# A change to a kernel

A Trainium2 kernel in Tile for eight cores. Each change is traced through the code before it is run; then its result is given, and at the end why.

## The inputs

From the reference program:

~~~python
kernel_name = 'mk_prb_d1_jaxref_r8_d39e0a'
~~~

The reference program's inputs, by name, type and shape, before any split over the cores:

~~~text
L0_attn_x: bfloat16 [4, 1024, 128]
L0_attn_w_qkv: bfloat16 [384, 128]
L0_attn_w_proj: bfloat16 [128, 128]
L0_attn_b_proj: bfloat16 [128]
L0_attn_rpe_q_table: bfloat16 [16, 8, 63]
L0_attn_rpe_k_table: bfloat16 [16, 8, 63]
L0_attn_rpe_v_table: bfloat16 [16, 63, 8]
L0_ffn_gate_w: bfloat16 [64, 128]
L0_ffn_gate_b: bfloat16 [64]
L0_ffn_w1: bfloat16 [64, 88, 128]
L0_ffn_w2: bfloat16 [64, 128, 88]
L0_ffn_w3: bfloat16 [64, 88, 128]
L0_ffn_ws1: bfloat16 [176, 128]
L0_ffn_ws2: bfloat16 [128, 176]
L0_ffn_ws3: bfloat16 [176, 128]
~~~

## The kernel

This version passes the check below. Parts that the changes do not touch are left out, as marked.

~~~python
import numpy as np
import concourse.bass as bass
import concourse.tile as tile
from concourse import mybir
BF = mybir.dt.bfloat16
F32 = mybir.dt.float32
I32 = mybir.dt.int32
U32 = mybir.dt.uint32
ACTF = mybir.ActivationFunctionType
ALU = mybir.AluOpType
AX = mybir.AxisListType
SCALE = 8 ** -0.5
EPS = 1e-5
GROUPS = [list(range(8))]
SAFE = 70.0 ** 2 / 3.0
def input_shard_spec():
    eight = ("core_a", "core_b", "hbm")
    return {
        "L0_ffn_w1": (eight, None, None),
        "L0_ffn_w2": (eight, None, None),
        "L0_ffn_w3": (eight, None, None),
    }
def units_of_bank(b):
    if b == 0:
        return [(J, J, 1, 128 * J, 0) for J in range(4)]
    if b == 1:
        return [(J, J - 1, 1, 128 * (J - 1), 0) for J in range(1, 5)]
    if b == 2:
        return [(0, 1, 1, 0, 1), (1, 2, 1, 128, 1), (2, 3, 1, 256, 1), (0, 3, 1, 384, 1)]
    if b == 3:
        return [(0, 2, 1, 0, 1), (1, 3, 1, 128, 1), (2, 0, 1, 256, 0), (3, 1, 1, 384, 0)]
    if b == 4:
        return [(3, 0, 1, 0, 0), (4, 0, 3, 128, 0)]
    return [(b, 0, 4, 0, 0)]
VIDX = {(0, J): J for J in range(8)}
VIDX.update({(1, J): 8 + J for J in range(3)})
def kernel(tc, ins, outs):
    nc = tc.nc
    V, S, G, T, Y = nc.vector, nc.scalar, nc.gpsimd, nc.tensor, nc.sync
# ... lines 40 to 43 left out
    def mm(o, l, r, start=False):
        T.matmul(o, lhsT=l, rhs=r, start=start, stop=True, skip_group_check=True)
    def view(t, offset, dims):
        a = t[:]
        return bass.AP(a.tensor, offset, [list(a.ap[0])] + [list(d) for d in dims])
    def flat(t):
        return t[:].rearrange("p a b -> p (a b)")
    with (
# ... lines 52 to 57 left out
        tc.tile_pool(name="dram", bufs=1, space=bass.MemoryType.DRAM) as D,
    ):
        def bank(shape=(128, 512), name="bk"):
            return PM.tile(list(shape), F32, name=name, tag="m")
        xt = C.tile([128, 8, 128], BF, name="xt")
        Y.dma_start(out=xt[:, 0:4], in_=x[bass.ds(pid * 512, 512), :].rearrange("(p t) c -> p t c", t=4))
        S.dma_start(out=xt[:, 4:8], in_=x[bass.ds((pid // 2) * 1024 + (1 - half) * 512, 512), :].rearrange("(p t) c -> p t c", t=4))
        wqkv = C.tile([128, 3, 128], BF, name="wqkv")
        Y.dma_start(out=wqkv[:], in_=ins["L0_attn_w_qkv"][:, :].rearrange("(a p) c -> p a c", p=128))
        rk_in = C.tile([128, 63], BF, name="rk_in")
        S.dma_start(out=rk_in[:], in_=ins["L0_attn_rpe_k_table"][:, :, :].rearrange("h d m -> (h d) m"))
        rq_in = C.tile([128, 63], BF, name="rq_in")
        Y.dma_start(out=rq_in[:], in_=ins["L0_attn_rpe_q_table"][:, :, :].rearrange("h d m -> (h d) m"))
        rv_ap = ins["L0_attn_rpe_v_table"][:, :, :]
        rvn = C.tile([1, 2, 128], BF, name="rvn")
        for j in range(2):
            Y.dma_start(out=rvn[:, j].rearrange("p (h d) -> p h d", d=8), in_=rv_ap[:, 62 * j, :][None])
        rv_in = C.tile([16, 63, 8], BF, name="rv_in")
        Y.dma_start(out=rv_in[:], in_=rv_ap)
        gw_in = C.tile([64, 128], BF, name="gw_in")
        Y.dma_start(out=gw_in[:], in_=ins["L0_ffn_gate_w"][:, :])
        gb = C.tile([128, 64], BF, name="gb")
        Y.dma_start(out=gb[:], in_=ins["L0_ffn_gate_b"][None, :].to_broadcast([128, 64]))
        wp_in = C.tile([128, 128], BF, name="wp_in")
        bp_in = C.tile([1, 128], BF, name="bp_in")
        ws1_in = C.tile([88, 2, 128], BF, name="ws1_in")
        ws3_in = C.tile([88, 2, 128], BF, name="ws3_in")
        ws2_in = C.tile([128, 176], BF, name="ws2_in")
        w1_in = C.tile([88, 8, 128], BF, name="w1_in")
        w3_in = C.tile([88, 8, 128], BF, name="w3_in")
        w2_in = C.tile([128, 8, 88], BF, name="w2_in")
        def late_loads():
            Y.dma_start(out=wp_in[:], in_=ins["L0_attn_w_proj"][:, :])
            Y.dma_start(out=bp_in[:], in_=ins["L0_attn_b_proj"][None, :])
            Y.dma_start(out=ws1_in[:], in_=ins["L0_ffn_ws1"][:, :].rearrange("(a p) c -> p a c", p=88))
            Y.dma_start(out=ws3_in[:], in_=ins["L0_ffn_ws3"][:, :].rearrange("(a p) c -> p a c", p=88))
            Y.dma_start(out=ws2_in[:], in_=ins["L0_ffn_ws2"][:, :])
            Y.dma_start(out=w1_in[:], in_=ins["L0_ffn_w1"][:, :, :].rearrange("e i c -> i e c"))
            Y.dma_start(out=w3_in[:], in_=ins["L0_ffn_w3"][:, :, :].rearrange("e i c -> i e c"))
            Y.dma_start(out=w2_in[:], in_=ins["L0_ffn_w2"][:, :, :].rearrange("e d i -> d e i"))
        def iota(shape, pattern, base, cm, name, dt=F32):
            t_ = C.tile(shape, dt, name=name)
            G.iota(t_[:], pattern, base=base, channel_multiplier=cm, allow_small_or_imprecise_dtypes=True)
            return t_
        def zero(t, eng=None):
            a = t[:]
            if len(a.shape) == 3:
                a = a.rearrange("p a b -> p (a b)")
            elif len(a.shape) == 4:
                a = a.rearrange("p a b c -> p (a b c)")
            (eng or G).memset(a.bitcast(U32), 0)
        warm = C.tile([128, 512], BF, name="warm")
        G.memset(warm[:].bitcast(U32), 0)
        def dummies(n):
            pw = bank()
            for _ in range(n):
                mm(pw[:], warm[:, 0:128], warm[:], start=True)
# ... lines 115 to 119 left out
        rtab = C.tile([128, 5, 32], F32, name="rtab")
# ... lines 121 to 127 left out
        vvs = C.tile([128, 11, 16, 32], BF, name="vv")
# ... lines 129 to 131 left out
        tq_p = C.tile([128, 320], BF, name="tq_p")
        tk_p = C.tile([128, 288], BF, name="tk_p")
# ... lines 134 to 137 left out
        kds = [C.tile([128, 4, 34, 32], BF, name=f"kd{i}") for i in range(2)]
        qds = [C.tile([128, 4, 512], BF, name=f"qd{i}") for i in range(2)]
        zero(kds[0])
        pv = PB.tile([16, 320, 8], BF, name="pv", tag="big", bufs=1)
        G.memset(pv[:].rearrange("h u d -> h (u d)").bitcast(U32), 0)
        bts = [C.tile([128, 16, 32], BF, name=f"bt{i}") for i in range(2)]
        kA, qA, tqs, tks, tvs = {}, {}, {}, {}, {}
        arr, wA = {}, {}
        PEe, DVEe = mybir.EngineType.PE, mybir.EngineType.DVE
        with tc.manual_schedule(engines={PEe, DVEe}):
            for nm in ("k", "q"):
                arr[nm] = C.tile([128, 16, 32], BF, name="arr_" + nm, tag={"k": "sG", "q": "sH"}[nm])
                zero(arr[nm], V)
            onesr = C.tile([1, 128], BF, name="onesr")
            V.memset(onesr[:], 1.0)
            ones16 = C.tile([16, 1], BF, name="ones16")
            V.memset(ones16[:], 1.0)
            odd = C.tile([128, 2], F32, name="odd")
            V.tensor_copy(odd[:, 0:1], odd_tab[:, bass.ds(pid, 1)])
            natp = C.tile([128, 1], F32, name="natp")
# ... lines 158 to 161 left out
            pint = C.tile([128, 4], I32, name="pint")
            for j, (op_, val) in enumerate(((ALU.bitwise_and, 31), (ALU.arith_shift_right, 3), (ALU.bitwise_and, 7), (ALU.bitwise_and, 63))):
                V.tensor_scalar(pint[:, j:j + 1], iopi[:], val, None, op0=op_)
            perm = C.tile([128, 128], BF, name="perm")
            V.tensor_scalar(perm[:], iof[:], natp[:], None, op0=ALU.is_equal)
            pf = C.tile([128, 4], F32, name="pf")
            V.tensor_copy(pf[:], pint[:])
            r31, pdiv8, pmod8, pmod64 = (pf[:, j:j + 1] for j in range(4))
            ident = C.tile([128, 128], BF, name="ident")
            V.tensor_scalar(ident[:], iof[:], iop[:], None, op0=ALU.is_equal)
            hm = C.tile([128, 16], F32, name="hm")
            V.tensor_scalar(hm[:], iof[:, :16], pdiv8, None, op0=ALU.is_equal)
            V.tensor_scalar(arr["k"][:, :, 0:8], iof[:].rearrange("p (h d) -> p h d", d=8), iop[:], None, op0=ALU.is_equal)
            def rsqrt(va, n, name, fill=()):
                fill = list(fill)
                def other():
                    if fill:
                        fill.pop(0)()
                yi = C.tile([128, n], I32, name=name + "_yi")
                V.tensor_scalar(yi[:], va.bitcast(I32), 1, None, op0=ALU.logical_shift_right)
                other()
                y = C.tile([128, n], F32, name=name + "_y")
                V.tensor_scalar(y[:].bitcast(I32), yi[:], -1, 0x5F3759DF, op0=ALU.mult, op1=ALU.add)
                other()
                t_ = C.tile([128, n], F32, name=name + "_t")
# ... lines 187 to 196 left out
            def norm(src, n, name, fill=()):
                st = C.tile([128, n, 6], F32, name=name + "_st")
                mv = C.tile([128, n, 2], F32, name=name + "_mv")
                for t in range(n):
                    V.bn_stats(st[:, t], src[t])
                for t in range(n):
                    V.bn_aggr(mv[:, t], st[:, t])
                va = C.tile([128, n], F32, name=name + "_va")
                V.tensor_scalar(va[:], mv[:, :, 1], EPS, None, op0=ALU.add)
                return mv, rsqrt(va[:], n, name, fill)
            rk = C.tile([128, 63], F32, name="rk")
            rq = C.tile([128, 63], F32, name="rq")
            blend = {}
            def eff1(nm, src):
                blend[nm] = C.tile([128, 63], F32, name=nm + "_t")
                V.tensor_scalar(blend[nm][:], src[:], is_even, None, op0=ALU.mult)
            def eff2(nm, src, dst):
                V.scalar_tensor_tensor(dst[:], src[:, ::-1], is_odd, blend[nm][:], op0=ALU.mult, op1=ALU.add)
            def arow(nm, row, tab, m):
                V.tensor_scalar(arr[nm][:, :, row], hm[:], tab[:, m:m + 1], SCALE, op0=ALU.mult, op1=ALU.mult)
            oh32 = C.tile([128, 32], F32, name="oh32")
            rtmp = C.tile([128, 5, 32], F32, name="rtmp")
            rowi = C.tile([128, 5], F32, name="rowi")
            fill = [
# ... lines 221 to 223 left out
                lambda: V.tensor_scalar(oh32[:], iof[:, :32], r31, None, op0=ALU.is_equal),
                lambda: V.tensor_tensor(rtmp[:], rtab[:], oh32[:].unsqueeze(1).to_broadcast([128, 5, 32]), op=ALU.mult),
            ]
            dummies(16)
            mv, rs = norm([xt[:, t] for t in range(8)], 8, "ln", fill)
            nmr = C.tile([128, 8], F32, name="nmr")
            V.scalar_tensor_tensor(nmr[:], mv[:, :, 0], -1.0, rs[:], op0=ALU.mult, op1=ALU.mult)
            xnb = C.tile([128, 1024], BF, name="xnb", tag="sA")
            for t in (4, 5, 6):
                S.activation(xnb[:, t * 128:t * 128 + 128], xt[:, t], ACTF.Identity, scale=rs[:, t:t + 1], bias=nmr[:, t:t + 1])
            for t in (7, 0, 1, 2, 3):
                V.tensor_scalar(xnb[:, t * 128:t * 128 + 128], xt[:, t], mv[:, t, 0:1], rs[:, t:t + 1], op0=ALU.subtract, op1=ALU.mult)
            V.tensor_reduce(rowi[:], rtmp[:], axis=AX.X, op=ALU.add)
            kon, qm0, qc0, qm1, qc1 = (rowi[:, j:j + 1] for j in range(5))
            wT = C.tile([128, 3, 128], BF, name="wT")
            pT = bank((128, 4, 128))
            for i in range(3):
                mm(pT[:, i], wqkv[:, i], ident[:], start=(i == 0))
            S.copy(wT[:], pT[:, 0:3])
            dummies(8)
            pA = {}
            for nm, i in (("k", 1), ("q", 0)):
                wA[nm] = C.tile([128, 512], BF, name="wA_" + nm)
                pA[nm] = bank()
                mm(pA[nm][:], wqkv[:, i], flat(arr[nm]), start=True)
                S.copy(wA[nm][:, 0:128], pA[nm][:, 0:128])
                V.tensor_copy(wA[nm][:, 128:512], pA[nm][:, 128:512])
            xnT = C.tile([128, 1024], BF, name="xnT")
# ... lines 252 to 257 left out
            def project(g, *halves):
                if halves[0]:
                    kA[g] = PB.tile([128, 1024], BF, name="kA", bufs=2)
                    qA[g] = PB.tile([128, 2, 512], BF, name="qA", bufs=2)
                for hf in halves:
                    p_ = bank()
                    mm(p_[:], wA["k"][:, g * 128:g * 128 + 128], xnT[:, hf * 512:hf * 512 + 512], start=True)
                    S.activation(kA[g][:, hf * 512:hf * 512 + 512], p_[:], ACTF.Identity, bias=kon)
                    if hf:
                        p_ = bank()
                        mm(p_[:], wA["q"][:, g * 128:g * 128 + 128], xnT[:, 0:512], start=True)
                        V.tensor_scalar(qA[g][:, 0], p_[:], qm0, qc0, op0=ALU.mult, op1=ALU.add)
                        V.tensor_scalar(qA[g][:, 1, 128:512], p_[:, 128:512], qm1, qc1, op0=ALU.mult, op1=ALU.add)
            project(0, 1, 0)
        k8_d = D.tile([8, 16, 544], BF, name="k8_d")
        q8_d = D.tile([8, 16, 512], BF, name="q8_d")
        k8 = C.tile([128, 1024], BF, name="k8", tag="sD")
        q8 = C.tile([128, 512], BF, name="q8", tag="sE")
        tq_d = D.tile([8, 16, 320], BF, name="tq_d")
        tk_d = D.tile([8, 16, 288], BF, name="tk_d")
        mask16 = C.tile([128, 512], BF, name="mask16")
        sel = C.tile([128, 32], BF, name="sel")
        def near_k():
            p_ = bank()
            mm(p_[:], wT[:, 1], xnT[:, 0:512], start=True)
            V.tensor_copy(k8[:, 0:512], p_[:])
            p_ = bank()
            mm(p_[:], wT[:, 1], xnT[:, 512:1024], start=True)
            S.copy(k8[:, 512:1024], p_[:])
            Y.dma_start(out=k8_d[:].rearrange("d h n -> h d n"), in_=k8[:, 0:544])
        def near_q():
            p_ = bank()
            mm(p_[:], wT[:, 0], xnT[:, 0:512], start=True)
            V.tensor_scalar(q8[:], p_[:], SCALE, None, op0=ALU.mult)
            Y.dma_start(out=q8_d[:].rearrange("d h n -> h d n"), in_=q8[:])
        def near_tables():
            V.tensor_scalar(tk_p[:, 127:188], rq[:, 1:62], rq[:, 0:1], SCALE, op0=ALU.subtract, op1=ALU.mult)
            V.tensor_scalar(tk_p[:, 188:286], rq[:, 62:63].to_broadcast([128, 98]), rq[:, 0:1], SCALE, op0=ALU.subtract, op1=ALU.mult)
            V.tensor_scalar(tk_p[:, 0:30], rq[:, 32:62], rq[:, 62:63], SCALE, op0=ALU.subtract, op1=ALU.mult)
            Y.dma_start(out=tk_d[:].rearrange("d h u -> h d u"), in_=tk_p[:])
            V.tensor_scalar(tq_p[:, 97:158], rk[:, 1:62], rk[:, 62:63], None, op0=ALU.subtract)
            V.tensor_scalar(tq_p[:, 0:97], rk[:, 0:1].to_broadcast([128, 97]), rk[:, 62:63], None, op0=ALU.subtract)
            V.tensor_scalar(tq_p[:, 287:317], rk[:, 1:31], rk[:, 0:1], None, op0=ALU.subtract)
            Y.dma_start(out=tq_d[:].rearrange("d h u -> h d u"), in_=tq_p[:])
            l15 = C.tile([128, 1], F32, name="l15")
            V.tensor_scalar(l15[:], pdiv8, -1.0, 15.0, op0=ALU.mult, op1=ALU.add)
            V.tensor_scalar(mask16[:], io16[:], l15[:], None, op0=ALU.is_equal)
            V.tensor_scalar(sel[:], iof[:, :32], pmod8, None, op0=ALU.is_equal)
        def expand(g, masks=True):
            krep = PB.tile([128, 4, 544], BF, name="krep", tag="rep", bufs=1)
            qrep = PB.tile([128, 4, 512], BF, name="qrep", tag="rep", bufs=1)
            tqs[g] = PB.tile([128, 4, 320], BF, name="tqx", bufs=2)
            tks[g] = PB.tile([128, 4, 288], BF, name="tkx", bufs=2)
            for dst, d_, n, step in ((krep, k8_d, 544, 0), (tks[g], tk_d, 288, 1), (qrep, q8_d, 512, 0), (tqs[g], tq_d, 320, 1)):
                a = d_[:]
                m = 4 * n - 16 * step
                src = bass.AP(a.tensor, a.offset + 4 * g * n, [[step, 16], [16 * n, 8], [1, m]])
                Y.dma_start(out=flat(dst)[:, 0:m], in_=src)
            kd, qd = kds[g % 2], qds[g % 2]
            V.tensor_tensor(kd[:, :, :, 0:16], krep[:].rearrange("p h (b l) -> p h b l", l=16), mask16[:, 0:16].unsqueeze(1).unsqueeze(1).to_broadcast([128, 4, 34, 16]), op=ALU.mult)
            (V if g == 0 else G).tensor_tensor(qd[:], qrep[:], mask16[:].unsqueeze(1).to_broadcast([128, 4, 512]), op=ALU.mult)
        rvt = C.tile([1, 2, 128], F32, name="rvt")
        rvrow = C.tile([1, 2, 128], BF, name="rvrow")
        def value_rows():
            V.tensor_scalar(rvt[:], rvn[:, ::-1], is_even[:1], None, op0=ALU.mult)
            V.scalar_tensor_tensor(rvrow[:], rvn[:], is_odd[:1], rvt[:], op0=ALU.mult, op1=ALU.add)
        def values(side, J0, n):
            p_ = bank((128, 4, 128))
            for k_ in range(n):
                J = J0 + k_
                mm(p_[:, k_], xnT[:, J * 128:J * 128 + 128], wT[:, 2], start=(k_ == 0))
                mm(p_[:, k_], onesr[:], rvrow[:, side])
            i = VIDX[(side, J0)]
            V.tensor_copy(vvs[:, i:i + n, :, 0:8], p_[:, 0:n].rearrange("p n (h d) -> p n h d", d=8))
        pv_d = D.tile([16, 320, 8], BF, name="pv_d")
        def value_tables():
            rv_t = C.tile([16, 63, 8], F32, name="rv_t")
            V.tensor_scalar(rv_t[:], rv_in[:], is_even[:16], None, op0=ALU.mult)
            rv = C.tile([16, 63, 8], F32, name="rv")
            V.scalar_tensor_tensor(rv[:], rv_in[:, ::-1, :], is_odd[:16], rv_t[:], op0=ALU.mult, op1=ALU.add)
            G.tensor_tensor(pv[:, 97:158], rv[:, 1:62], rv[:, 62:63].to_broadcast([16, 61, 8]), op=ALU.subtract)
            G.tensor_tensor(pv[:, 0:97], rv[:, 0:1].to_broadcast([16, 97, 8]), rv[:, 62:63].to_broadcast([16, 97, 8]), op=ALU.subtract)
            G.tensor_tensor(pv[:, 287:317], rv[:, 1:31], rv[:, 0:1].to_broadcast([16, 30, 8]), op=ALU.subtract)
            Y.dma_start(out=pv_d[:], in_=pv[:])
            for i in range(2):
                zero(bts[i])
            zero(kds[1])
        def load_tv(g):
            a = pv_d[:]
            tvs[g] = PB.tile([128, 4, 190, 8], BF, name="tvx", bufs=2)
            src = bass.AP(a.tensor, a.offset + 4 * g * 320 * 8, [[8, 128], [320 * 8, 4], [1, 190 * 8]])
            Y.dma_start(out=tvs[g][:].rearrange("p h u d -> p h (u d)"), in_=src)
        pidf = C.tile([128, 1], F32, name="pidf")
        ident32 = C.tile([128, 128], F32, name="ident32")
        upper = C.tile([128, 128], BF, name="upper")
        asel = C.tile([128, 4, 128], BF, name="asel")
        iob = C.tile([128, 512], BF, name="iob")
        def late_constants():
            V.tensor_copy(pidf[:], pid_tab[:, bass.ds(pid, 1)])
            V.tensor_scalar(ident32[:], iof[:], iop[:], None, op0=ALU.is_equal)
            V.tensor_scalar(upper[:], iof[:], iop[:], None, op0=ALU.is_ge)
            zero(asel)
            V.tensor_scalar(asel[:].rearrange("p g (h r) -> p (g h) r", r=32)[:, :, 0:8], iof[:].rearrange("p (h d) -> p h d", d=8), iop[:], None, op0=ALU.is_equal)
            G.iota(iob[:], [[1, 512]], base=-256, channel_multiplier=0, allow_small_or_imprecise_dtypes=True)
        wpP = C.tile([128, 4, 128], BF, name="wpP")
        oT = [C.tile([128, 2, 512], BF, name=f"oT{g}") for g in range(4)]
        def scores(items, ps):
            uns = [units_of_bank(b) for b, h in items]
            for n in range(4):
                for k_, (b, h) in enumerate(items):
                    if n < len(uns[k_]):
                        J, it, nit, col, side = uns[k_][n]
                        g, r = h // 4, 32 * (h % 4)
                        mm(ps[:, k_, col:col + 128 * nit], kA[g][r:r + 32, J * 128:J * 128 + 128], qA[g][r:r + 32, side, it * 128:(it + nit) * 128], start=(n == 0))
        def op(grp, n, o, l, r, start=False):
            return (grp, max(n, 60), lambda: mm(o, l, r, start=start))
# ... lines 374 to 381 left out
            def kb(grp, col, n, jb, sec, c):
                blk = view(kd, (hh * 34 + jb) * 32 + 16 * sec, [[1, 32]])
                ops.append(op(grp, n, ps[32 * grp:32 * grp + 32, col:col + n], blk, tk[:, hh, c:c + n]))
            def qb(cb, c, t0, nt):
                for grp in range(4):
                    ops.append(op(grp, 16 * nt, p4[32 * grp:32 * grp + 32, 0:nt, 16 * cb:16 * cb + 16], tq[:, hh, c + 32 * grp:c + 32 * grp + 32], qh[:, t0:t0 + nt, cb, :]))
# ... lines 388 to 407 left out
        def value_ops(b, h, pr, av, started):
            ops = []
            r = 32 * (h % 4)
            for J, it, nit, col, side in units_of_bank(b):
                ops.append(op(h % 4, 128 * nit, av[r:r + 32, it * 128:(it + nit) * 128], vvs[:, VIDX[(side, J)], h, :], pr[:, col:col + 128 * nit], start=(h not in started)))
                started.add(h)
            return ops
# ... lines 415 to 418 left out
            def part(cb, lo, t0, nt, src, first=False):
                for grp in range(4):
                    l = tvs[h // 4][:, h % 4, lo + 4 * grp:lo + 4 * grp + 4, :].rearrange("p u d -> p (u d)")
                    ops.append(op(grp, 16 * nt, t4[32 * grp:32 * grp + 32, t0:t0 + nt, 16 * cb:16 * cb + 16], l, src[:, 0:nt, 16 * cb:16 * cb + 16], start=first))
# ... lines 423 to 429 left out
        def run_ops(ops):
            queues = [[o for o in ops if o[0] == grp] for grp in range(4)]
            at, t_ = [0] * 4, [0] * 4
            while True:
                live = [grp for grp in range(4) if at[grp] < len(queues[grp])]
                if not live:
                    break
                grp = min(live, key=lambda k_: (t_[k_], k_))
                _, cost, call = queues[grp][at[grp]]
                call()
                at[grp] += 1
                t_[grp] += cost
        def finish_group(g, av):
            at = W.tile([128, 512], F32, name="at", bufs=1)
            V.transpose(at[:], av[:])
            a3 = at[:].rearrange("p (n r) -> p n r", r=32)
            rec = W.tile([128, 16], F32, name="rec", bufs=2)
            V.reciprocal(rec[:], a3[:, :, 8])
            bt = bts[g % 2]
            V.tensor_tensor(bt[:, :, 0:8], a3[:, :, 0:8], rec[:].unsqueeze(2).to_broadcast([128, 16, 8]), op=ALU.mult)
            V.transpose(oT[g][:, 0], flat(bt))
            V.tensor_copy(oT[g][:, 1], oT[g][:, 0, ::-1])
        SIZES = [3, 2]
        def attend(groups, orders, hooks):
# ... lines 454 to 459 left out
            while len(done_groups) < len(groups):
                ops = []
                fresh = []
                if pos < len(items):
# ... lines 464 to 467 left out
                    ps = PS.tile([128, big, 512], F32, name=f"s{big}", tag=f"s{big}", bufs=1)
# ... lines 469 to 475 left out
                    pr = PB.tile([128, 3, 512], BF, name="pr", bufs=8)
# ... lines 477 to 487 left out
                while ready and count < 5:
                    b, h = ready[0]
                    g = h // 4
                    if g not in avs:
                        if any(k_ not in done_groups for k_ in avs):
                            break
                        avs[g] = PAV.tile([128, 512], F32, name="av")
# ... lines 495 to 505 left out
                for h, te in masks:
                    tm = W.tile([128, 512], BF, name="tm", bufs=3)
# ... lines 508 to 513 left out
                todo.append(fresh)
                if len(todo) >= (2 if step > 3 else 9):
                    while len(todo) > 1:
                        ready += todo.pop(0)
                for f in hooks.get(step, ()):
                    f()
                step += 1
        FAR = [5, 6, 7, 4, 3, 0, 1, 2]
        STAG = [[0, 1, 2, 5, 6, 7, 3, 4], [5, 0, 1, 2, 6, 7, 3, 4], [5, 6, 7, 0, 1, 2, 3, 4], [5, 6, 7, 3, 0, 1, 2, 4]]
        orders = [[FAR] * 4, STAG, STAG, STAG]
        E = {}
        gx = C.tile([128, 512], F32, name="gx", tag="sF")
        gxb = C.tile([128, 512], BF, name="gxb")
        gwT = C.tile([128, 64], F32, name="gwT")
        cum_d = D.tile([8, 8, 512], BF, name="cum_d")
        def softmax64(pl, n, name):
            mx = C.tile([128, n], F32, name=name + "_mx")
            V.tensor_reduce(mx[:], pl, axis=AX.X, op=ALU.max)
            sc = C.tile([128, n, 64], F32, name=name + "_sc")
            V.tensor_tensor(sc[:], pl, mx[:].unsqueeze(2).to_broadcast([128, n, 64]), op=ALU.subtract)
            S.activation(sc[:], sc[:], ACTF.Exp)
            sm = C.tile([128, n], F32, name=name + "_sm")
            V.tensor_reduce(sm[:], sc[:], axis=AX.X, op=ALU.add)
            V.reciprocal(sm[:], sm[:])
            return sc, sm
        def gate1a():
            for t in range(4):
                E["xn32", t] = C.tile([128, 128], F32, name=f"xn32_{t}")
                G.tensor_scalar(E["xn32", t][:], xt[:, t], mv[:, t, 0:1], rs[:, t:t + 1], op0=ALU.subtract, op1=ALU.mult)
        def gate1b():
            p_ = bank()
            mm(p_[:, 0:64], gw_in[:], ident[:64, :64], start=True)
            V.tensor_copy(gwT[:], p_[:, 0:64])
            pg = bank((128, 4, 128))
            for t in range(4):
                mm(pg[:, t], E["xn32", t][:], ident32[:], start=(t == 0))
            V.tensor_copy(gx[:].rearrange("p (q t) -> p q t", t=4), pg[:].rearrange("p t q -> p q t"))
            G.tensor_copy(gxb[:], gx[:])
        def gate2a():
            pl = bank((128, 4, 64))
# ... lines 554 to 556 left out
            mt = C.tile([128, 4, 64], F32, name="mt")
            top = C.tile([128, 4, 8], F32, name="top")
            msel = C.tile([128, 4, 64], BF, name="msel")
# ... lines 560 to 564 left out
        def gate2b():
            msel = E["msel"]
            pc = bank((64, 4, 128))
            for t in range(4):
                mm(pc[:, t], msel[:, t], upper[:], start=(t == 0))
            cum = C.tile([64, 512], BF, name="cum", tag="sE")
            V.tensor_copy(cum[:], flat(pc))
            with tc.collective(replica_groups=GROUPS, shared_outs=[cum_d[:]], sems=1) as cc:
                (recv,) = cc.sems
                cc.remote_dma_broadcast_einops(cum_d[:], cum[:], remote_sem=recv, rearrange="R (S e) f -> S e R f")
                cc.wait_inc(recv, 16, acquire=[cum_d[:]])
        w1T = C.tile([128, 8, 88], BF, name="w1T")
        w3T = C.tile([128, 8, 88], BF, name="w3T")
        s1T = C.tile([128, 2, 88], BF, name="s1T")
        s3T = C.tile([128, 2, 88], BF, name="s3T")
        s2T = C.tile([88, 2, 128], BF, name="s2T")
        def weights_up(src, dst, e0):
            p_ = bank((128, 4, 88))
            for e in range(4):
                mm(p_[:, e], src[:, e0 + e], ident[:88, :88], start=(e == 0))
            V.tensor_copy(dst[:, e0:e0 + 4], p_[:])
        def weights_down(e0):
            if e0 == 0:
                E["w2T"] = C.tile([88, 8, 128], BF, name="w2T", tag="sA")
            w2T = E["w2T"]
            p_ = bank((88, 4, 128))
            for e in range(4):
                mm(p_[:, e], w2_in[:, e0 + e], ident[:], start=(e == 0))
            V.tensor_copy(w2T[:, e0:e0 + 4], p_[:])
        def weights_shared():
            p_ = bank((128, 4, 88))
            for a in range(2):
                mm(p_[:, a], ws1_in[:, a], ident[:88, :88], start=(a == 0))
                mm(p_[:, 2 + a], ws3_in[:, a], ident[:88, :88])
            V.tensor_copy(s1T[:], p_[:, 0:2])
            V.tensor_copy(s3T[:], p_[:, 2:4])
            p_ = bank((88, 4, 128))
            for a in range(2):
                mm(p_[:, a], ws2_in[:, a * 88:a * 88 + 88], ident[:], start=(a == 0))
            V.tensor_copy(s2T[:], p_[:, 0:2])
        def weights_out():
            wpT = C.tile([128, 128], BF, name="wpT")
            p_ = bank((128, 4, 128))
            mm(p_[:, 0], wp_in[:], ident[:], start=True)
            V.tensor_copy(wpT[:], p_[:, 0])
            E["wpT"] = wpT
        def weights_out2():
            wpT = E["wpT"]
            p_ = bank((128, 4, 128))
            for g in range(4):
                mm(p_[:, g], asel[:, g], wpT[:], start=(g == 0))
            V.tensor_copy(wpP[:], p_[:])
        def swiglu(p1, p3, name, tag=None):
            th = W.tile([88, 512], F32, name="th", bufs=1)
            S.activation(th[:], p1, ACTF.Tanh, scale=0.5)
            V.scalar_tensor_tensor(th[:], th[:], 1.0, p1, op0=ALU.add, op1=ALU.mult)
            h_ = C.tile([88, 512], BF, name=name, tag=tag or name)
            V.scalar_tensor_tensor(h_[:], th[:], 0.5, p3, op0=ALU.mult, op1=ALU.mult)
            return h_
        hs = {}
        def shared_up(a):
            p1 = bank((88, 512))
            mm(p1[:], s1T[:, a], gxb[:], start=True)
            p3 = bank((88, 512))
            mm(p3[:], s3T[:, a], gxb[:], start=True)
            hs[a] = swiglu(p1[:], p3[:], f"hs{a}", ("sG", "sH")[a])
        def shared_down():
            E["acc"] = acc = C.tile([128, 4, 128], F32, name="acc", tag="sF")
            pz = bank((128, 4, 128))
            for t in range(4):
                mm(pz[:, t], onesr[:], bp_in[:], start=(t == 0))
                for a in range(2):
                    mm(pz[:, t], hs[a][:, t::4], s2T[:, a])
            V.tensor_tensor(acc[:], pz[:], xt[:, 0:4], op=ALU.add)
        flag = C.tile([1, 1], I32, name="flag")
        m4 = C.tile([16, 5], F32, name="m4")
        def bound(part):
            if part == 0:
                E["hmb"] = C.tile([128, 16], BF, name="hmb")
                V.tensor_copy(E["hmb"][:], hm[:])
                E["sq"] = []
                for j, (src, lo_, n, sc_) in enumerate(((q8, 0, 512, 1.0), (k8, 0, 512, 1.0), (k8, 512, 512, 1.0), (rk, 0, 63, 1.0), (rq, 0, 63, SCALE))):
                    sq = C.tile([128, n], BF, name=f"sq{j}")
                    G.tensor_tensor(sq[:], src[:, lo_:lo_ + n], src[:, lo_:lo_ + n], op=ALU.mult)
                    E["sq"].append(sq)
            if part == 1:
                for j in range(5):
                    p_ = bank()
                    n = 63 if j > 2 else 512
                    mm(p_[:16, 0:n], E["hmb"][:], E["sq"][j][:], start=True)
                    V.tensor_reduce(m4[:, j:j + 1], p_[:16, 0:n], axis=AX.X, op=ALU.max)
            if part == 2:
                b_ = C.tile([16, 4], F32, name="b_")
                V.tensor_tensor(b_[:, 0:1], m4[:, 1:2], m4[:, 2:3], op=ALU.max)
                V.tensor_tensor(b_[:, 1:2], b_[:, 0:1], m4[:, 3:4], op=ALU.add)
                V.tensor_tensor(b_[:, 1:2], b_[:, 1:2], m4[:, 0:1], op=ALU.mult)
                V.scalar_tensor_tensor(b_[:, 0:1], b_[:, 0:1], SCALE * SCALE, m4[:, 4:5], op0=ALU.mult, op1=ALU.mult)
                V.tensor_tensor(b_[:, 0:1], b_[:, 0:1], b_[:, 1:2], op=ALU.add)
                okb = C.tile([16, 1], BF, name="okb")
                V.tensor_scalar(okb[:], b_[:, 0:1], SAFE, None, op0=ALU.is_le)
                p_ = bank()
                mm(p_[:1, 0:1], okb[:], ones16[:], start=True)
                V.tensor_scalar(flag[:], p_[:1, 0:1], -1.0, 16.0, op0=ALU.mult, op1=ALU.add)
        def slots1():
            crows = cum_d[:].rearrange("e r (k f) -> (e r k) f", f=128)
            E["crows"] = crows
            cr = C.tile([128, 2, 128], BF, name="cr")
            G.dma_start(out=cr[:], in_=crows.rearrange("(a p) f -> p a f", p=128))
            u32t = C.tile([128, 32], F32, name="u32t")
            G.tensor_scalar(u32t[:], iof[:, :32], r31, None, op0=ALU.is_ge)
            ei = C.tile([128, 2], I32, name="ei")
            V.tensor_scalar(ei[:, 0:1], iopi[:], 5, None, op0=ALU.arith_shift_right)
            V.tensor_scalar(ei[:, 1:2], iopi[:], 6, None, op0=ALU.arith_shift_right)
            ef = C.tile([128, 2], F32, name="ef")
            V.tensor_copy(ef[:], ei[:])
            slot_e = iota([128, 2, 128], [[2, 2], [1, 2], [0, 64]], 0, 0, "slot_e")
            esel = C.tile([128, 2, 128], BF, name="esel")
# ... lines 682 to 685 left out
        def slots2():
            cr, u32t, esel, e_of, crows = (E[k_] for k_ in ("cr", "u32t", "esel", "e_of", "crows"))
            pre = bank((128, 4, 32))
            cw = C.tile([128, 2, 32], BF, name="cw")
# ... lines 690 to 693 left out
            full_t = C.tile([128, 4, 32], F32, name="full_t")
            V.tensor_scalar(full_t[:], pre[:], pmod64, None, op0=ALU.is_le)
            ntile = C.tile([128, 4], F32, name="ntile")
            V.tensor_reduce(ntile[:], full_t[:], axis=AX.X, op=ALU.add)
            V.tensor_tensor(full_t[:], full_t[:], pre[:], op=ALU.mult)
            rank = C.tile([128, 4], F32, name="rank")
            V.tensor_reduce(rank[:], full_t[:], axis=AX.X, op=ALU.max)
            V.tensor_scalar(rank[:], rank[:], -1.0, pmod64, op0=ALU.mult, op1=ALU.add)
            rowf = C.tile([128, 4], F32, name="rowf")
            V.tensor_scalar(rowf[:], ntile[:], 31.0, None, op0=ALU.min)
            V.scalar_tensor_tensor(rowf[:], e_of[:], 32.0, rowf[:], op0=ALU.mult, op1=ALU.add)
            rowu = C.tile([128, 4], U32, name="rowu")
            V.tensor_copy(rowu[:], rowf[:])
            gr = C.tile([128, 4, 128], BF, name="gr")
# ... lines 708 to 710 left out
        def slots3():
            ntile, rank, gr = E["ntile"], E["rank"], E["gr"]
            tin_f = C.tile([128, 4], F32, name="tin_f")
            junk = C.tile([128, 128], BF, name="junk")
            for k_ in range(4):
                V.tensor_scalar(junk[:], gr[:, k_], rank[:, k_:k_ + 1], 0.0, op0=ALU.is_le, op1=ALU.add, accum_out=tin_f[:, k_:k_ + 1])
            tok = C.tile([128, 4], F32, name="tok")
            V.scalar_tensor_tensor(tok[:], ntile[:], 128.0, tin_f[:], op0=ALU.mult, op1=ALU.add)
            toku = C.tile([128, 4], U32, name="toku")
            tokc = C.tile([128, 4], F32, name="tokc")
            V.tensor_scalar(tokc[:], tok[:], 4095.0, None, op0=ALU.min)
            V.tensor_copy(toku[:], tokc[:])
            xe = C.tile([128, 4, 128], BF, name="xe")
# ... lines 724 to 726 left out
        E["ally"] = ally = PB.tile([128, 8, 528], BF, name="ally", tag="big", bufs=1)
        def expert1a():
            xe = E["xe"]
            emv, ers = norm([xe[:, k_] for k_ in range(4)], 4, "eln")
            E["xn"] = [C.tile([128, 128], BF, name=f"xne{k_}") for k_ in range(4)]
            for k_ in range(4):
                V.tensor_scalar(E["xn"][k_][:], xe[:, k_], emv[:, k_, 0:1], ers[:, k_:k_ + 1], op0=ALU.subtract, op1=ALU.mult)
        def expert1b():
            xeT = C.tile([128, 512], BF, name="xeT")
            pe = bank((128, 4, 128))
            for k_ in range(4):
                mm(pe[:, k_], E["xn"][k_][:], ident[:], start=(k_ == 0))
            V.tensor_copy(xeT[:], flat(pe))
            E["xeT"] = xeT
        def expert2():
            xeT, e_of = E["xeT"], E["e_of"]
            gwTb = C.tile([128, 64], BF, name="gwTb")
# ... lines 744 to 748 left out
            eg = C.tile([128, 4], F32, name="eg")
            V.scalar_tensor_tensor(eg[:], pidf[:].to_broadcast([128, 4]), 8.0, e_of[:], op0=ALU.mult, op1=ALU.add)
            wsl = C.tile([128, 4], F32, name="wsl")
            for k_ in range(4):
                oh = W.tile([128, 64], F32, name="oh")
# ... lines 754 to 756 left out
            E["wsl"] = wsl
        def expert3():
            xeT = E["xeT"]
            p1 = bank((88, 512))
            p3 = bank((88, 512))
            for p_, w_ in ((p1, w1T), (p3, w3T)):
                for e in range(8):
                    mm(p_[:, 64 * e:64 * e + 64], w_[:, e], xeT[:, 64 * e:64 * e + 64], start=(e == 0))
            E["he"] = swiglu(p1[:], p3[:], "he", "sC")
        def expert4():
# ... lines 767 to 771 left out
            pay = C.tile([128, 4, 132], BF, name="pay")
# ... lines 773 to 776 left out
            V.tensor_copy(pay[:, :, 129], E["tin_f"][:])
            with tc.collective(replica_groups=GROUPS, shared_outs=[ally[:]], sems=1) as cc:
                (recv,) = cc.sems
                cc.remote_dma_broadcast_einops(ally[:], flat(pay), remote_sem=recv, repeat="R p f -> S p R f")
                cc.wait_inc(recv, 16, acquire=[ally[:]])
        al4 = ally[:].rearrange("p r (k f) -> p (r k) f", f=132)
        yT = C.tile([128, 512], BF, name="yT")
        def combine1():
            rel = C.tile([128, 32], F32, name="rel")
            V.scalar_tensor_tensor(rel[:], al4[:, :, 128], 128.0, al4[:, :, 129], op0=ALU.mult, op1=ALU.add)
            offs = C.tile([128, 1], F32, name="offs")
            V.tensor_scalar(offs[:], pidf[:], -512.0, -256.0, op0=ALU.mult, op1=ALU.add)
            V.tensor_scalar(rel[:], rel[:], offs[:], None, op0=ALU.add)
            E["rel"] = rel
            E["pm"] = bank()
        def combine2(s0):
            for s_ in range(s0, s0 + 4):
                ohs = W.tile([128, 512], BF, name="ohs", bufs=4)
                V.tensor_scalar(ohs[:], iob[:], E["rel"][:, s_:s_ + 1], None, op0=ALU.is_equal)
                mm(E["pm"][:], al4[:, s_, 0:128], ohs[:], start=(s_ == 0))
        def combine3():
            V.tensor_copy(yT[:], E["pm"][:])
        lo = half * 512
        def project_out(po, gs, first):
            for g in gs:
                of = oT[g][:].rearrange("p a n -> p (a n)")
                for t in range(4):
                    mm(po[:, t], of[:, bass.ds(lo + t, 128, step=4)], wpP[:, g], start=(first and g == gs[0] and t == 0))
        def early_out():
            E["base"] = base = C.tile([128, 4, 128], F32, name="base", tag="sD")
            po = bank((128, 4, 128))
            for t in range(4):
                mm(po[:, t], yT[:, t::4], ident[:], start=(t == 0))
            project_out(po, (0, 1, 2), False)
            V.tensor_tensor(base[:], E["acc"][:], po[:], op=ALU.add)
        hooks = {
            0: [near_k, value_rows], 1: [near_q, near_tables, lambda: expand(0)], 2: [lambda: values(0, 4, 4), value_tables, lambda: load_tv(0)],
            3: [lambda: values(0, 0, 4)], 4: [lambda: values(1, 0, 3), late_loads, late_constants],
            5: [gate1a], 7: [gate1b], 8: [gate2a], 11: [gate2b], 9: [lambda: project(1, 1)], 10: [lambda: project(1, 0), lambda: expand(1)],
            12: [weights_shared, lambda: load_tv(1)], 13: [lambda: shared_up(0)], 14: [lambda: shared_up(1)], 17: [shared_down],
            15: [slots1, lambda: bound(0)], 16: [slots2, lambda: bound(1)], 18: [weights_out, lambda: bound(2)], 19: [weights_out2],
            20: [slots3, lambda: project(2, 1)], 21: [lambda: project(2, 0), lambda: expand(2)], 22: [lambda: load_tv(2), lambda: weights_up(w1_in, w1T, 0)],
            23: [lambda: weights_up(w1_in, w1T, 4)], 24: [lambda: weights_up(w3_in, w3T, 0), expert1a], 25: [lambda: weights_up(w3_in, w3T, 4)],
            26: [expert1b], 27: [lambda: weights_down(0)], 28: [expert2, lambda: weights_down(4)], 29: [expert3], 32: [expert4],
            33: [lambda: project(3, 1)], 34: [lambda: project(3, 0), lambda: expand(3)], 35: [lambda: load_tv(3)],
            38: [combine1, lambda: combine2(0)], 39: [lambda: combine2(4)], 40: [lambda: combine2(8)], 41: [lambda: combine2(12)], 42: [lambda: combine2(16)],
            43: [lambda: combine2(20)], 44: [lambda: combine2(24)], 45: [lambda: combine2(28)], 47: [combine3], 49: [early_out],
        }
        with tc.manual_schedule(engines={mybir.EngineType.PE}):
            attend([0, 1, 2, 3], orders, hooks)
        po = bank((128, 4, 128))
        project_out(po, (3,), True)
        fin = C.tile([128, 512], BF, name="fin")
        V.tensor_tensor(fin[:], flat(E["base"]), flat(po), op=ALU.add)
        every = PB.tile([128, 8, 512], BF, name="every", tag="big", bufs=1)
        with tc.collective(replica_groups=GROUPS, shared_outs=[every[:]], sems=1) as cc:
            (recv,) = cc.sems
            cc.remote_dma_broadcast_einops(every[:], fin[:], remote_sem=recv, repeat="R p f -> S p R f")
            cc.wait_inc(recv, 16, acquire=[every[:]])
        o_ap = out[:, :, :]
        dst = bass.AP(o_ap.tensor, 0, [[512, 128], [65536, 8], [1, 512]])
        Y.dma_start(out=dst, in_=every[:])
~~~

## The check

Each version is built for the chip and then run in the instruction-level simulator with its race detector on. The run must end, and the outputs must be finite and agree with the reference within bounds. A version can fail by a data race, a semaphore race, a deadlock, NaN or inf, wrong values, a read of memory that it has not written, or a refusal by the build. The simulator fills memory that was never written with NaN and refuses most reads of bytes that still belong to an earlier tile. Tile gives a tile its slot at its first write; tiles of one tag take their slots in the order in which the code first writes them, while other ready work may be reordered; a deadlock over slots is found when the kernel is built.

## Change 1, to the kernel above

~~~diff
--- before.py
+++ after.py
@@ -141,10 +141,10 @@
         pv = PB.tile([16, 320, 8], BF, name="pv", tag="big", bufs=1)
         G.memset(pv[:].rearrange("h u d -> h (u d)").bitcast(U32), 0)
         bts = [C.tile([128, 16, 32], BF, name=f"bt{i}") for i in range(2)]
-        kA, qA, tqs, tks, tvs = {}, {}, {}, {}, {}
+        kA, qA, tqs, tks, tvs, E = {}, {}, {}, {}, {}, {}
         arr, wA = {}, {}
-        PEe, DVEe = mybir.EngineType.PE, mybir.EngineType.DVE
-        with tc.manual_schedule(engines={PEe, DVEe}):
+        ORDERED = {mybir.EngineType.PE, mybir.EngineType.DVE, mybir.EngineType.Activation, mybir.EngineType.SP}
+        with tc.manual_schedule(engines=ORDERED):
             for nm in ("k", "q"):
                 arr[nm] = C.tile([128, 16, 32], BF, name="arr_" + nm, tag={"k": "sG", "q": "sH"}[nm])
                 zero(arr[nm], V)
@@ -235,11 +235,6 @@
                 V.tensor_scalar(xnb[:, t * 128:t * 128 + 128], xt[:, t], mv[:, t, 0:1], rs[:, t:t + 1], op0=ALU.subtract, op1=ALU.mult)
             V.tensor_reduce(rowi[:], rtmp[:], axis=AX.X, op=ALU.add)
             kon, qm0, qc0, qm1, qc1 = (rowi[:, j:j + 1] for j in range(5))
-            wT = C.tile([128, 3, 128], BF, name="wT")
-            pT = bank((128, 4, 128))
-            for i in range(3):
-                mm(pT[:, i], wqkv[:, i], ident[:], start=(i == 0))
-            S.copy(wT[:], pT[:, 0:3])
             dummies(8)
             pA = {}
             for nm, i in (("k", 1), ("q", 0)):
@@ -268,7 +263,15 @@
                         mm(p_[:], wA["q"][:, g * 128:g * 128 + 128], xnT[:, 0:512], start=True)
                         V.tensor_scalar(qA[g][:, 0], p_[:], qm0, qc0, op0=ALU.mult, op1=ALU.add)
                         V.tensor_scalar(qA[g][:, 1, 128:512], p_[:, 128:512], qm1, qc1, op0=ALU.mult, op1=ALU.add)
+            for t in range(4):
+                E["xn32", t] = C.tile([128, 128], F32, name=f"xn32_{t}", tag=f"sx{t}")
+                G.tensor_scalar(E["xn32", t][:], xt[:, t], mv[:, t, 0:1], rs[:, t:t + 1], op0=ALU.subtract, op1=ALU.mult)
             project(0, 1, 0)
+            wT = C.tile([128, 3, 128], BF, name="wT")
+            pT = bank((128, 4, 128))
+            for i in range(3):
+                mm(pT[:, i], wqkv[:, i], ident[:], start=(i == 0))
+            S.copy(wT[:], pT[:, 0:3])
         k8_d = D.tile([8, 16, 544], BF, name="k8_d")
         q8_d = D.tile([8, 16, 512], BF, name="q8_d")
         k8 = C.tile([128, 1024], BF, name="k8", tag="sD")
@@ -304,18 +307,22 @@
             V.tensor_scalar(mask16[:], io16[:], l15[:], None, op0=ALU.is_equal)
             V.tensor_scalar(sel[:], iof[:, :32], pmod8, None, op0=ALU.is_equal)
         def expand(g, masks=True):
-            krep = PB.tile([128, 4, 544], BF, name="krep", tag="rep", bufs=1)
-            qrep = PB.tile([128, 4, 512], BF, name="qrep", tag="rep", bufs=1)
+            krep = PB.tile([128, 4, 544], BF, name="krep", bufs=1)
+            qrep = PB.tile([128, 4, 512], BF, name="qrep", bufs=1)
             tqs[g] = PB.tile([128, 4, 320], BF, name="tqx", bufs=2)
             tks[g] = PB.tile([128, 4, 288], BF, name="tkx", bufs=2)
-            for dst, d_, n, step in ((krep, k8_d, 544, 0), (tks[g], tk_d, 288, 1), (qrep, q8_d, 512, 0), (tqs[g], tq_d, 320, 1)):
+            for dst, d_, n, step in ((krep, k8_d, 544, 0), (qrep, q8_d, 512, 0), (tks[g], tk_d, 288, 1), (tqs[g], tq_d, 320, 1)):
                 a = d_[:]
                 m = 4 * n - 16 * step
                 src = bass.AP(a.tensor, a.offset + 4 * g * n, [[step, 16], [16 * n, 8], [1, m]])
                 Y.dma_start(out=flat(dst)[:, 0:m], in_=src)
-            kd, qd = kds[g % 2], qds[g % 2]
+            E["krep", g], E["qrep", g] = krep, qrep
+        def mask_k(g):
+            kd, krep = kds[g % 2], E["krep", g]
             V.tensor_tensor(kd[:, :, :, 0:16], krep[:].rearrange("p h (b l) -> p h b l", l=16), mask16[:, 0:16].unsqueeze(1).unsqueeze(1).to_broadcast([128, 4, 34, 16]), op=ALU.mult)
-            (V if g == 0 else G).tensor_tensor(qd[:], qrep[:], mask16[:].unsqueeze(1).to_broadcast([128, 4, 512]), op=ALU.mult)
+        def mask_q(g):
+            qd, qrep = qds[g % 2], E["qrep", g]
+            V.tensor_tensor(qd[:], qrep[:], mask16[:].unsqueeze(1).to_broadcast([128, 4, 512]), op=ALU.mult)
         rvt = C.tile([1, 2, 128], F32, name="rvt")
         rvrow = C.tile([1, 2, 128], BF, name="rvrow")
         def value_rows():
@@ -521,25 +528,20 @@
         FAR = [5, 6, 7, 4, 3, 0, 1, 2]
         STAG = [[0, 1, 2, 5, 6, 7, 3, 4], [5, 0, 1, 2, 6, 7, 3, 4], [5, 6, 7, 0, 1, 2, 3, 4], [5, 6, 7, 3, 0, 1, 2, 4]]
         orders = [[FAR] * 4, STAG, STAG, STAG]
-        E = {}
         gx = C.tile([128, 512], F32, name="gx", tag="sF")
-        gxb = C.tile([128, 512], BF, name="gxb")
+        gxb = C.tile([128, 512], BF, name="gxb", tag="sK")
         gwT = C.tile([128, 64], F32, name="gwT")
         cum_d = D.tile([8, 8, 512], BF, name="cum_d")
         def softmax64(pl, n, name):
             mx = C.tile([128, n], F32, name=name + "_mx")
             V.tensor_reduce(mx[:], pl, axis=AX.X, op=ALU.max)
-            sc = C.tile([128, n, 64], F32, name=name + "_sc")
+            sc = C.tile([128, n, 64], F32, name=name + "_sc", tag="sI")
             V.tensor_tensor(sc[:], pl, mx[:].unsqueeze(2).to_broadcast([128, n, 64]), op=ALU.subtract)
             S.activation(sc[:], sc[:], ACTF.Exp)
             sm = C.tile([128, n], F32, name=name + "_sm")
             V.tensor_reduce(sm[:], sc[:], axis=AX.X, op=ALU.add)
             V.reciprocal(sm[:], sm[:])
             return sc, sm
-        def gate1a():
-            for t in range(4):
-                E["xn32", t] = C.tile([128, 128], F32, name=f"xn32_{t}")
-                G.tensor_scalar(E["xn32", t][:], xt[:, t], mv[:, t, 0:1], rs[:, t:t + 1], op0=ALU.subtract, op1=ALU.mult)
         def gate1b():
             p_ = bank()
             mm(p_[:, 0:64], gw_in[:], ident[:64, :64], start=True)
@@ -728,7 +730,7 @@
         def expert1a():
             xe = E["xe"]
             emv, ers = norm([xe[:, k_] for k_ in range(4)], 4, "eln")
-            E["xn"] = [C.tile([128, 128], BF, name=f"xne{k_}") for k_ in range(4)]
+            E["xn"] = [C.tile([128, 128], BF, name=f"xne{k_}", tag=f"sx{k_}") for k_ in range(4)]
             for k_ in range(4):
                 V.tensor_scalar(E["xn"][k_][:], xe[:, k_], emv[:, k_, 0:1], ers[:, k_:k_ + 1], op0=ALU.subtract, op1=ALU.mult)
         def expert1b():
@@ -780,7 +782,6 @@
                 cc.remote_dma_broadcast_einops(ally[:], flat(pay), remote_sem=recv, repeat="R p f -> S p R f")
                 cc.wait_inc(recv, 16, acquire=[ally[:]])
         al4 = ally[:].rearrange("p r (k f) -> p (r k) f", f=132)
-        yT = C.tile([128, 512], BF, name="yT")
         def combine1():
             rel = C.tile([128, 32], F32, name="rel")
             V.scalar_tensor_tensor(rel[:], al4[:, :, 128], 128.0, al4[:, :, 129], op0=ALU.mult, op1=ALU.add)
@@ -795,7 +796,8 @@
                 V.tensor_scalar(ohs[:], iob[:], E["rel"][:, s_:s_ + 1], None, op0=ALU.is_equal)
                 mm(E["pm"][:], al4[:, s_, 0:128], ohs[:], start=(s_ == 0))
         def combine3():
-            V.tensor_copy(yT[:], E["pm"][:])
+            E["yT"] = C.tile([128, 512], BF, name="yT", tag="sK")
+            V.tensor_copy(E["yT"][:], E["pm"][:])
         lo = half * 512
         def project_out(po, gs, first):
             for g in gs:
@@ -806,23 +808,55 @@
             E["base"] = base = C.tile([128, 4, 128], F32, name="base", tag="sD")
             po = bank((128, 4, 128))
             for t in range(4):
-                mm(po[:, t], yT[:, t::4], ident[:], start=(t == 0))
+                mm(po[:, t], E["yT"][:, t::4], ident[:], start=(t == 0))
             project_out(po, (0, 1, 2), False)
             V.tensor_tensor(base[:], E["acc"][:], po[:], op=ALU.add)
         hooks = {
-            0: [near_k, value_rows], 1: [near_q, near_tables, lambda: expand(0)], 2: [lambda: values(0, 4, 4), value_tables, lambda: load_tv(0)],
-            3: [lambda: values(0, 0, 4)], 4: [lambda: values(1, 0, 3), late_loads, late_constants],
-            5: [gate1a], 7: [gate1b], 8: [gate2a], 11: [gate2b], 9: [lambda: project(1, 1)], 10: [lambda: project(1, 0), lambda: expand(1)],
-            12: [weights_shared, lambda: load_tv(1)], 13: [lambda: shared_up(0)], 14: [lambda: shared_up(1)], 17: [shared_down],
-            15: [slots1, lambda: bound(0)], 16: [slots2, lambda: bound(1)], 18: [weights_out, lambda: bound(2)], 19: [weights_out2],
-            20: [slots3, lambda: project(2, 1)], 21: [lambda: project(2, 0), lambda: expand(2)], 22: [lambda: load_tv(2), lambda: weights_up(w1_in, w1T, 0)],
-            23: [lambda: weights_up(w1_in, w1T, 4)], 24: [lambda: weights_up(w3_in, w3T, 0), expert1a], 25: [lambda: weights_up(w3_in, w3T, 4)],
-            26: [expert1b], 27: [lambda: weights_down(0)], 28: [expert2, lambda: weights_down(4)], 29: [expert3], 32: [expert4],
-            33: [lambda: project(3, 1)], 34: [lambda: project(3, 0), lambda: expand(3)], 35: [lambda: load_tv(3)],
-            38: [combine1, lambda: combine2(0)], 39: [lambda: combine2(4)], 40: [lambda: combine2(8)], 41: [lambda: combine2(12)], 42: [lambda: combine2(16)],
-            43: [lambda: combine2(20)], 44: [lambda: combine2(24)], 45: [lambda: combine2(28)], 47: [combine3], 49: [early_out],
+            0: [near_k, value_rows],
+            1: [near_q, near_tables, lambda: expand(0)],
+            2: [lambda: values(0, 4, 4), value_tables],
+            3: [lambda: values(0, 0, 4), lambda: load_tv(0), late_constants],
+            4: [lambda: values(1, 0, 3), gate1b],
+            5: [late_loads], 8: [lambda: expand(1)],
+            6: [gate2a],
+            7: [lambda: mask_k(0), lambda: mask_q(0)],
+            9: [gate2b],
+            10: [lambda: project(1, 1), lambda: load_tv(1)],
+            11: [lambda: project(1, 0), weights_shared], 12: [lambda: mask_k(1), lambda: mask_q(1)],
+            13: [lambda: shared_up(0)],
+            14: [slots1],
+            15: [lambda: shared_up(1)],
+            16: [slots2, lambda: expand(2)],
+            17: [shared_down, lambda: bound(0)],
+            18: [lambda: load_tv(2), lambda: bound(1)],
+            20: [lambda: project(2, 1), lambda: bound(2)],
+            21: [slots3, lambda: project(2, 0)],
+            22: [lambda: mask_k(2), lambda: weights_up(w1_in, w1T, 0)],
+            23: [lambda: mask_q(2), lambda: weights_up(w1_in, w1T, 4)],
+            24: [weights_out],
+            25: [lambda: weights_up(w3_in, w3T, 0)],
+            26: [weights_out2, lambda: weights_up(w3_in, w3T, 4)],
+            27: [expert1a, lambda: expand(3)],
+            28: [lambda: weights_down(0)],
+            29: [expert1b, lambda: load_tv(3)],
+            30: [lambda: weights_down(4)],
+            31: [expert2],
+            32: [expert3],
+            33: [lambda: project(3, 1), lambda: mask_k(3)],
+            34: [lambda: project(3, 0), lambda: mask_q(3)],
+            35: [expert4],
+            41: [combine1, lambda: combine2(0)],
+            42: [lambda: combine2(4)],
+            43: [lambda: combine2(8)],
+            44: [lambda: combine2(12)],
+            45: [lambda: combine2(16)],
+            46: [lambda: combine2(20)],
+            47: [lambda: combine2(24)],
+            48: [lambda: combine2(28)],
+            50: [combine3],
+            52: [early_out],
         }
-        with tc.manual_schedule(engines={mybir.EngineType.PE}):
+        with tc.manual_schedule(engines=ORDERED):
             attend([0, 1, 2, 3], orders, hooks)
         po = bank((128, 4, 128))
         project_out(po, (3,), True)
~~~

### Trace

1. The diff, hunk by hunk.
   - `E` is created early. `ORDERED` adds Activation and SP to the in-order engines of the first block.
   - `wT`/`pT` (tag "m", one bank) move after `project(0, 1, 0)`.
   - The four `xn32` tiles move ahead of `project(0, 1, 0)`, on G, with tags `sx0` to `sx3`.
   - `krep` and `qrep` get a tag each (bufs=1). The order of the four loads changes, and the two multiplies become `mask_k` and `mask_q`, both on V.
   - `gxb` and `yT` share `sK`, the softmax `sc` tiles share `sI`, and `xne` shares `sx`.
   - `gate1a` goes, the hooks are re-timed, and `attend` runs under `ORDERED`.

2. Names. `E` exists before `E["xn32", t]` is stored, and the later `E = {}` is removed, so nothing wipes it. `mv` and `rs` come from `mv, rs = norm(...)` above the G writes. `xt`, `mv`, `rs` and `xn32` are all SBUF, so GpSimd may use them. `near_k` at step 0 is the first printed user of `wT` after its `S.copy`, which is now the last statement of the first block. Lines 252 to 257 are left out.

3. Space. `rep` had one slot of 4*544*2 = 4352 bytes; now there are 4352 and 4096. Sharing saves 1024 (`yT`), 1024 (one `sc`) and 4*256 = 1024 (`xne`). Growth is 1024 bytes per partition. The total cannot be formed.

4. Does `krep` with one buffer block the in-order SP queue? `expand(1)` is at step 8, after `mask_k(0)` and `mask_q(0)` at step 7. `expand(2)` (16) follows the masks of 12, and `expand(3)` (27) follows those of 22 and 23. Every overwriting DMA stands after the V read that frees the slot, and of the SP loads that V read depends only on earlier ones. No cycle.

5. `tqx` and `tkx` have two buffers. `expand(2)` needs group 0's near reads finished. Group 0 is 8 banks x 4 heads = 32 items, at 5 per two steps, so they are issued by about step 12, ahead of 16. `expand(3)` at 27 needs group 1's near reads finished, and group 1's last item, the 64th, falls near step 25. `tvx` at 18 and 29 reuses the slots of groups 0 and 1. Those PE reads need no SP load queued behind the reuse: the next such loads serve a group two later.

6. The fixed V order raises a question at `sE`. `cum` is written by V at step 9, yet `bound(0)` at step 17 still reads `q8` on G: `for j, (src, lo_, n, sc_) in enumerate(((q8, ...`. Can V stand at `cum` for ever? The G multiply needs only `q8` and a fresh `sq0` slot, and G is outside `ORDERED`, so it may be taken as ready work before `cum`. It waits for nothing V issues after `cum`. The NaN or stale-read form is shut out too, since the slot is released only after all accessors.

7. Other shared tags.
   - `sx`: `xn32` is last read in `gate1b` (4); `xne` is written at 27.
   - `sK`: `gxb` is read in `shared_up` (13, 15); `yT` is written at 50. Any use in `gate2a` or `expert2` is in left-out lines.
   - `sI`: `gate2a` (6), then `expert2` (31); their remaining reads are left out.
   - `sF`: `gx` precedes `acc` at 17. `sD`: `k8` precedes `base` at 52, after `bound(0)` at 17.
   - `sG`/`sH`: `arr` is read by the first-block matmuls before `hs`.

8. Producers before consumers among the hooks. `late_constants` (3) gives `ident32` to `gate1b` (4). `late_loads` (5) precedes `weights_shared` (11). `gate1b` 4, `gate2a` 6, `gate2b` 9, `slots1` 14, `slots2` 16, `slots3` 21, `expert1a` 27, `expert1b` 29, `expert2` 31, `expert3` 32, `expert4` 35 and `combine1` 41 stay in order. `weights_up` (22 to 26) and `weights_down` (28, 30) precede `expert3` and `expert4`. `bound` goes 17, 18, 20. `values` at 2, 3, 4 keeps its steps, and `load_tv(0)` at 3 still precedes the relaxed `step > 3` point.

9. Are the masks written before the near products read them in group 0? `FAR` places banks 0, 1, 2 last. If items go bank by bank over four heads, 20 items come first. Eight steps (0 to 7) take 4*5 = 20 items, so the first near item falls in step 8, and the masks run in step 7's hooks. This fits exactly.

10. Group 1 is tighter. Its first item, number 32, is bank 0 by `STAG[0]`. Steps 0 to 11 take 30. If step 12 takes three, item 32 falls inside step 12, ahead of that step's `mask_q(1)`, and `qds[1]` would be read unwritten; `kds[1]` is at least zeroed. If step 12 takes two (sizes starting with 2, or a chunk cut at the group's end), item 32 comes at step 13 and the write is in time. The choice of size and the making of `items` are left out in `attend`, so the printed lines fix neither case. `project(1, 0)` at 11 serves both.

11. Groups 2 and 3. Item 64 falls at step 25, with masks at 22 and 23. Item 96 falls at step 38, with masks at 33 and 34. `kds[0]` is rewritten at 22, after group 0's reads; `kds[1]` at 33, after group 1's near step 25. Both are clear.

12. Does `early_out` at 52 still run? 128 items end at step 50 or 51. `todo` holds the last fresh entry one step more, so values run at step 52 or later, and hooks come at the end of that same iteration. `E["base"]` is then set before `fin`.

13. PSUM. `E["pm"]` holds one "m" slot from 41 to `combine3` at 50, and no other printed hook in that range calls `bank()`. The Trainium skill's PSUM page says first_mm clears bits for a whole bank on the 32-partition quadrants that the matmul writes; each new bank's first matmul here has `start=True`, `combine2` at s_ == 0 included, and that one writes all 128 partitions. No other accumulation group is printed inside that bank.

14. Weighing. No cycle appears with ACT and SP in order, and the shared tags have ordered lifetimes. The riskiest access is the read of `qds[1]` by group 1's first near item. What would close it is `12: [lambda: mask_k(1), lambda: mask_q(1)]`, if that item falls at step 13. No printed line proves it falls at 12, so the forecast leans to a pass, with an unwritten read as the chief alternative.

Verdict before the run: it passes the check (chance of passing: 60 in 100).

### Result

The version read memory that it had not written, or went out of bounds.

~~~text
concourse.bass_interp.WorkerFailure: Worker process crashed during simulation: 1 (exit code 1), 2 (exit code 1), 3 (exit code 1), 4 (exit code 1), 5 (exit code 1), 6 (exit code 1), 7 (exit code 1), 8 (exit code 1)
Worker 1 raised RuntimeError: Attempt to read data for sbuf tensor qd1_180 (id: 36) accessed memory that's uninitialized
(The other workers' errors are in this exception's `raised`, and on stderr.)
~~~

## Trying a fix

Step 10 found it: `qd1` is `qds[1]`, read before `mask_q(1)` writes it. All eight workers crashed; worker 1's message names the tile. The hook line at 12 set it off; the masks must precede that step, and step 10 is where the passing kernel had them.

~~~diff
--- before.py
+++ after.py
@@ -822,6 +822,6 @@
             7: [lambda: mask_k(0), lambda: mask_q(0)],
             9: [gate2b],
-            10: [lambda: project(1, 1), lambda: load_tv(1)],
-            11: [lambda: project(1, 0), weights_shared], 12: [lambda: mask_k(1), lambda: mask_q(1)],
+            10: [lambda: project(1, 1), lambda: mask_k(1), lambda: mask_q(1), lambda: load_tv(1)],
+            11: [lambda: project(1, 0), weights_shared],
             13: [lambda: shared_up(0)],
             14: [slots1],
~~~

The masks of group 1 now stand two steps ahead of step 12, and their loads are issued at step 8, so no wait cycle is added. No tile or byte is added. Items 64 and 96 fall at steps 25 and 38, behind their masks, and group 0's masks fit exactly. What remains is a fault hidden behind this one: a race or an early read among the re-timed hooks or left-out lines. A pass is likely. Chance of passing: 83 in 100.

The patched version passed the check.

The run confirms that `qds[1]` is written in time when `mask_q(1)` is hooked at step 10; the patched version was not run on a chip. The patch cures the fault and keeps the split and the early loads. It gives up two of the four steps between `expand(1)` at 8 and the masks. By the count, step 11's hooks would also do. Moving `mask_k(1)` too was not tested alone.

## Why change 1 failed

The first write must precede the first read in program order. `for f in hooks.get(step, ()):` stands after the step's items, so a mask hooked at 12 comes after the items of 12, and no dependency can hold back a read traced before it. The kernel before the change multiplied inside `expand(1)`, hooked at 10. On a chip (not run) the same matmuls would take leftover SBUF bytes and zeroed keys, giving wrong scores.

The trace in hindsight. Step 10 found the place and the arithmetic, then left it undecided: "the printed lines fix neither case". `SIZES = [3, 2]` is printed, with the 3 first. Read in that order, even steps take three, so step 12 takes items 30 to 32; how `attend` picks the size is left out, but the failed run bears this reading out, since an item first taken at 13 would have found `qds[1]` written by the hooks of 12. The case "sizes starting with 2" runs against it, and the cut at a group's end had no printed line behind it; either would have put item 32 at step 13, where the read would have been in order.

Step 14 then asked for proof that the item "falls at 12" and leaned to a pass, although `qds[1]` has no earlier printed writer. The counts for items 20, 64 and 96 in steps 9 and 11 agree with the patched version's pass.

To carry over. When a write that a read depends on, the buffer's first or a later one, moves to a later numbered hook, count the items taken through that step with the printed sizes in their printed order. If hooks run after the step's items, the write must sit at least one step before the step in which an item first reads what it writes.
